# A change to a kernel

A Trainium2 kernel in raw Bass. Each change is traced through the code before it is run; then its result is given, and at the end why.

## The inputs

From the reference program:

~~~python
kernel_name = 'mk_prb_d1_jaxref_r4_a7c8ca'
~~~

The reference program's inputs, by name, type and shape:

~~~text
L0_attn_input_data: float32 [2, 2048, 256]
L0_attn_W1: float32 [256, 256]
L0_attn_bias1: float32 [256]
L0_attn_W2: float32 [256, 256]
L0_attn_bias2: float32 [256]
L0_attn_memory_weights: float32 [41, 256]
L0_ffn_weight: float32 [256, 256]
L0_ffn_alpha: float32 [1]
L0_ffn_bias: float32 [256]
~~~

## The kernel

This version passes the check below. Parts that the changes do not touch are left out, as marked.

~~~python
import concourse.bass as bass
from concourse import mybir
from contextlib import ExitStack
def fsmn_ternary_layer(nc, x_in, W1_in, b1_in, W2_in, b2_in, mw_in, w_in, alpha_in, bias_in,
                       ident_in, tapsum_in, out):
    f32 = mybir.dt.float32
    f32r = mybir.dt.float32r
    ALU = mybir.AluOpType
    ACT = mybir.ActivationFunctionType
    AX = mybir.AxisListType
    B, S, D = x_in.shape
    TAPS = mw_in.shape[0] - 1
    P = 128
    KH = D // P
    TILES = B * S // P
    CH = 4
    N = CH * P
    CHUNKS = TILES // CH
    CPB = CHUNKS // B
    L = 32
    Q = P // L
    NB = S // L
    LAGS = (TAPS + L - 2) // L + 1
    LEAD = LAGS - 1
    G = KH * L
    GS = 4
    SLOTS = 4
    USES = G // GS // SLOTS
    RUN = LAGS * L
    WROW = P
    assert L - 1 + RUN <= WROW
    C_TAPS, C_TAIL, C_SUM, C_MW0, C_B1, C_ALL = 0, TAPS, 2 * TAPS, 2 * TAPS + 1, 2 * TAPS + 2, 2 * TAPS + 3
    EPS = 1e-5
    WARM = 16
    FIRST = 3
    THRESH = 0.7 / (D * D)
    x_dram = x_in.rearrange("b (t p) c -> p (b t) c", p=P)
    out_dram = out.rearrange("b (t p) c -> p (b t) c", p=P)
    taps_dram = nc.dram_tensor("padded_taps", [Q, G, WROW], f32, kind="Internal")
    ctx = ExitStack()
    with ctx:
        def sb(name, shape, dt=f32):
            return ctx.enter_context(nc.sbuf_tensor(name, shape, dt))
        def sem(name):
            return ctx.enter_context(nc.semaphore(name))
        x = sb("x", [P, TILES, D])
        p = sb("p", [P, G, B, LEAD + NB])
        runs = sb("runs", [P, G, RUN])
        T = [sb(f"T{s}", [P, GS, LAGS, Q, L]) for s in range(SLOTS)]
        y = sb("y", [P, G, B * NB])
        yT0 = p[:, 0:L, :, :].rearrange("p g b n -> p (g b n)")[:, 0:B * S]
        yT1 = [sb(f"yT1_{j}", [P, N]) for j in range(2)]
        xn = [sb(f"xn{j}", [P, CH, D]) for j in range(2)]
        hi = [[sb(f"hi{j}{h}", [P, N], f32r) for h in range(KH)] for j in range(2)]
        lo = [[sb(f"lo{j}{h}", [P, N], f32r) for h in range(KH)] for j in range(2)]
        ffn = [sb(f"ffn{u}", [P, 2 * D]) for u in range(2)]
        stats = [sb(f"stats{j}", [P, CH, 6]) for j in range(2)]
        meanvar = [sb(f"meanvar{j}", [P, CH, 2]) for j in range(2)]
# ... lines 59 to 66 left out
        ones = sb("ones", [P, P])
        tapsum = sb("tapsum", [TAPS + 2, C_ALL])
        mw = sb("mw", [TAPS + 2, D])
        W1 = sb("W1", [P, KH, D])
        W2 = sb("W2", [P, KH, D])
        W1h, W1l = sb("W1h", [P, KH, D], f32r), sb("W1l", [P, KH, D], f32r)
        W2h, W2l = sb("W2h", [P, KH, D], f32r), sb("W2l", [P, KH, D], f32r)
        w, tern = (ffn[u][:, :].rearrange("p (h d) -> p h d", h=KH) for u in range(2))
        wneg = yT1[0][:, :].rearrange("p (h d) -> p h d", h=KH)
        wabs = sb("wabs", [P, 1])
        warm = sb("warm", [P, 1])
        wT = sb("wT", [P, KH, D], f32r)
        delta = sb("delta", [P, 2])
        alpha = sb("alpha", [P, 1])
        biases = sb("biases", [P, 2, D])
        taps = sb("taps", [P, KH, C_ALL])
        wpad = sb("wpad", [P, KH, WROW])
        xsums = sb("xsums", [P, KH, CHUNKS])
        xsum = sb("xsum", [P, KH, B])
# ... lines 86 to 88 left out
        constT = sb("constT", [P, KH, B, P])
        tail = sb("tail", [P, KH, TAPS])
        biasrow = sb("biasrow", [P, D])
        rows = sb("rows", [P, B, D])
        edge = sb("edge", [TAPS, D])
        def bank(name):
            return ctx.enter_context(nc.psum_tensor(name, [P, N], f32))
        xT_ps = [bank(f"xT_ps{h}") for h in range(KH)]
        pT_ps = [bank(f"pT_ps{h}") for h in range(KH)]
        o_ps = [bank(f"o_ps{u}") for u in range(2)]
        y_ps = [bank(f"y_ps{u}") for u in range(2)]
# ... lines 100 to 105 left out
        zeroed = sem("zeroed")
# ... lines 107 to 110 left out
        runs_loaded = sem("runs_loaded")
        T_built = [sem(f"T_built{s}") for s in range(SLOTS)]
        stats_done, agg_done, var_done, std_done = sem("stats_done"), sem("agg_done"), sem("var_done"), sem("std_done")
        rinv_done, newt_done, newt2_done, rstd_done = sem("rinv_done"), sem("newt_done"), sem("newt2_done"), sem("rstd_done")
# ... lines 115 to 119 left out
        pT_mm = [sem(f"pT_mm{h}") for h in range(KH)]
        p_done = [sem(f"p_done{h}") for h in range(KH)]
        o_mm = [sem(f"o_mm{u}") for u in range(2)]
        o_taken = [sem(f"o_taken{u}") for u in range(2)]
        ffn_added = [sem(f"ffn_added{u}") for u in range(2)]
        xsum_done, total_mm, const_a, const_done = sem("xsum_done"), sem("total_mm"), sem("const_a"), sem("const_done")
        constT_done, tail_done, rows_mm, edge_mm = sem("constT_done"), sem("tail_done"), sem("rows_mm"), sem("edge_mm")
        biasrow_done, rows_done, edge_done, rows_added, edge_added = (
            sem("biasrow_done"), sem("rows_done"), sem("edge_done"), sem("rows_added"), sem("edge_added"))
        y_mm = [sem(f"y_mm{u}") for u in range(2)]
        y_done = [sem(f"y_done{u}") for u in range(2)]
        first_half_used = sem("first_half_used")
        yT0_done, yT1_done = sem("yT0_done"), sem("yT1_done")
        yhi_done = [sem(f"yhi_done{h}") for h in range(KH)]
        ylo_done = [sem(f"ylo_done{h}") for h in range(KH)]
        out_done = [sem(f"out_done{u}") for u in range(2)]
        out_stored = sem("out_stored")
        ds = bass.ds
        chunk_tiles = lambda k, first=0, count=CH: ds(k * CH + first, count)
        turn = lambda k: k + 2
        block = ctx.enter_context(nc.Block())
        def build_T(engine, s, q, use):
            rows_q = slice(q * L, (q + 1) * L)
            engine.tensor_copy(T[s][rows_q, :, :, q, :],
                               runs[rows_q, ds(use * (SLOTS * GS) + s * GS, GS), :].rearrange("p g (l j) -> p g l j", j=L)
                               ).then_inc(T_built[s], 1)
        @block.sync
        def _(sp):
            def load_x(k):
                sp.dma_start(x[:, k * CH:(k + 1) * CH, :], x_dram[:, k * CH:(k + 1) * CH, :]).then_inc(x_loaded[k], 16)
            for u in range(2):
                sp.dma_start(x[:, 2 * u:2 * u + 2, :], x_dram[:, 2 * u:2 * u + 2, :]).then_inc(x0_loaded[u], 16)
            sp.dma_start(W1[:, :, :], W1_in.rearrange("(h p) c -> p h c", p=P)).then_inc(W1_loaded, 16)
            sp.dma_start(ident[:, :], ident_in).then_inc(ident_loaded, 16)
            load_x(1)
            sp.dma_start(w, w_in.rearrange("(h p) d -> p h d", p=P)).then_inc(w_loaded, 16)
            sp.dma_start(mw[0:TAPS + 1, :], mw_in).then_inc(mw_loaded, 16)
            sp.dma_start(mw[TAPS + 1:TAPS + 2, :], b1_in.rearrange("(a c) -> a c", a=1)).then_inc(mw_loaded, 16)
            sp.dma_start(tapsum[:, :], tapsum_in).then_inc(mw_loaded, 16)
            load_x(2)
            sp.dma_start(alpha[:, :], alpha_in.partition_broadcast(P)).then_inc(small_loaded, 16)
            sp.dma_start(biases[:, 0, :], b2_in.partition_broadcast(P)).then_inc(small_loaded, 16)
            sp.dma_start(biases[:, 1, :], bias_in.partition_broadcast(P)).then_inc(small_loaded, 16)
            for k in range(3, CHUNKS // 2):
                load_x(k)
            sp.wait_ge(wpad_done, 1)
            for q in range(Q):
                sp.dma_start(taps_dram[q, :, :].rearrange("(h r) x -> r h x", h=KH),
                             wpad[q * L:(q + 1) * L, :, :]).then_inc(taps_stored, 16)
            for k in range(CHUNKS // 2, CHUNKS):
                load_x(k)
            sp.wait_ge(taps_stored, 16 * Q)
            for q in range(Q):
                sp.dma_start(runs[q * L:(q + 1) * L, :, :],
                             bass.AP(tensor=taps_dram, offset=q * G * WROW, ap=[[1, L], [WROW, G], [1, RUN]])
                             ).then_inc(runs_loaded, 16)
            sp.dma_start(W2[:, :, :], W2_in.rearrange("(h p) c -> p h c", p=P)).then_inc(W2_loaded, 16)
            def store(k, u):
                sp.wait_ge(out_done[u], k + 1)
                sp.dma_start(out_dram[:, chunk_tiles(k, 2 * u, 2), :], x[:, chunk_tiles(k, 2 * u, 2), :]
                             ).then_inc(out_stored, 16)
            with sp.Fori(0, CHUNKS - 1) as k:
                for u in range(2):
                    store(k, u)
            store(CHUNKS - 1, 0)
            for t in range(2):
                sp.wait_ge(out_done[1], CHUNKS + t)
                sp.dma_start(out_dram[:, TILES - 2 + t, :], x[:, TILES - 2 + t, :]).then_inc(out_stored, 16)
            sp.wait_ge(out_stored, 16 * (2 * CHUNKS + 1))
        @block.gpsimd
        def _(pool):
            nc.gpsimd.memset(ones[:, :], 1.0).then_inc(zeroed, 1)
            nc.gpsimd.memset(wpad[:, :, :], 0.0).then_inc(zeroed, 1)
            nc.gpsimd.memset(p[:, :, :, 0:LEAD], 0.0).then_inc(zeroed, 1)
            for s in range(SLOTS):
                if s == SLOTS - 1:
                    pool.wait_ge(W1h_done, 1)
                    nc.gpsimd.tensor_tensor(W1l[:, :, :], W1[:, :, :], W1h[:, :, :].bitcast(f32),
                                            ALU.subtract).then_inc(W1l_done, 1)
                nc.gpsimd.memset(T[s][:, :, :, :, :], 0.0).then_inc(zeroed, 1)
            pool.wait_ge(delta_done, 2)
            nc.gpsimd.tensor_scalar(wneg, w, delta[:, 1:2], None, ALU.is_lt).then_inc(wneg_done, 1)
            pool.wait_ge(zeroed, 2)
            pool.wait_ge(taps_done, 1)
            nc.gpsimd.tensor_copy(wpad[:, :, L - 1:L - 1 + TAPS], taps[:, :, 0:TAPS]).then_inc(wpad_done, 1)
            pool.wait_ge(small_loaded, 16 * 3)
            nc.gpsimd.tensor_tensor(biasrow[:, :], biases[:, 0, :], biases[:, 1, :], ALU.add).then_inc(biasrow_done, 1)
            def add_ffn(k):
                for u in range(2):
                    pool.wait_ge(o_taken[u], k + 1)
                    at = x[:, chunk_tiles(k, 2 * u, 2), :]
                    nc.gpsimd.tensor_tensor(at, at, ffn[u][:, :].rearrange("p (t c) -> p t c", t=2),
                                            ALU.add).then_inc(ffn_added[u], 1)
            with pool.Fori(0, CHUNKS - 1) as k:
                add_ffn(k)
            pool.wait_ge(rows_done, 1)
            for b in range(B):
                with pool.Fori(0, 2 * CPB) as k:
                    at = x[:, ds(k * 2 + b * (2 * 2 * CPB), 2), :]
                    pool.wait_ge(ffn_added[1], CHUNKS - 1)
                    nc.gpsimd.tensor_tensor(at, at, rows[:, b:b + 1, :].to_broadcast([P, 2, D]),
                                            ALU.add).then_inc(rows_added, 1)
            pool.wait_ge(edge_done, 1)
            pool.wait_ge(rows_added, 2 * CHUNKS)
            for b in range(B):
                at = x[0:TAPS, b * CPB * CH, :]
                if b:
                    pool.wait_ge(edge_added, b)
                nc.gpsimd.tensor_tensor(at, at, edge[:, :], ALU.add).then_inc(edge_added, 1)
            add_ffn(CHUNKS - 1)
            def y_low(k, j):
                pool.wait_ge(yhi_done[0], k + 1)
                nc.gpsimd.tensor_tensor(lo[j][0][:, :], yT0[:, ds(k * N, N)], hi[j][0][:, :].bitcast(f32),
                                        ALU.subtract).then_inc(ylo_done[0], 1)
            with pool.Fori(0, CHUNKS // 2) as i:
                for j in range(2):
                    y_low(2 * i + j, j)
        @block.scalar
        def _(act):
            def root(n, j, tiles=slice(0, CH)):
                act.wait_ge(var_done, n)
                nc.scalar.activation(std[j][:, tiles], var[j][:, tiles], ACT.Sqrt).then_inc(std_done, 1)
            def normalise_tile(k, j, t):
                return nc.scalar.activation(xn[j][:, t, :], x[:, k * CH + t, :], ACT.Identity,
                                            bias=shift[j][:, t:t + 1], scale=rstd[j][:, t:t + 1])
            def normalise(k, j, reused):
                act.wait_ge(shift_done, turn(k))
                if reused:
                    act.wait_ge(xT_mm[KH - 1], k - 1)
                for t in range(CH):
                    last = normalise_tile(k, j, t)
                last.then_inc(xn_done, 1)
            def x_high(k, j, reused):
                for h in range(KH):
                    act.wait_ge(xT_mm[h], k + 1)
                    if reused and h == 0:
                        act.wait_ge(o_mm[1], k - 1)
                    nc.scalar.activation(hi[j][h][:, :], xT_ps[h][:, :], ACT.Copy,
                                         accum_out=xsums[:, h, ds(k, 1)]).then_inc(hi_done[h], 1)
            def take_ffn(k):
                for u in range(2):
                    act.wait_ge(o_mm[u], k + 1)
                    act.wait_ge(ffn_added[u], k)
                    nc.scalar.activation(ffn[u][:, :], o_ps[u][:, :], ACT.Copy,
                                         scale=alpha[:, 0:1]).then_inc(o_taken[u], 1)
            act.wait_ge(zeroed, 1)
            nc.scalar.activation(warm[:, :], ones[:, 0:1], ACT.Sqrt)
            root(1, 0, slice(0, 2))
            act.wait_ge(W1_loaded, 16)
            nc.scalar.activation(W1h[:, :, :], W1[:, :, :], ACT.Copy).then_inc(W1h_done, 1)
            root(2, 0, slice(2, CH))
            def normalise_first(k, j):
                act.wait_ge(shift_done, turn(k) if k else 1)
                if k >= 2:
                    act.wait_ge(xT_mm[KH - 1], k - 1)
                for t in range(2):
                    normalise_tile(k, j, t).then_inc(xn_first[0], 1)
            normalise_first(0, 0)
            act.wait_ge(w_loaded, 16)
            nc.scalar.activation(wneg, w, ACT.Abs, accum_out=wabs[:, 0:1]).then_inc(wabs_done, 1)
            x_high(0, 0, False)
            root(turn(1), 1)
            normalise_first(1, 1)
            x_high(1, 1, False)
            act.wait_ge(wT_mm, 1)
            nc.scalar.activation(wT[:, :, :], y_ps[1][:, :].rearrange("p (h o) -> p h o", h=KH),
                                 ACT.Copy).then_inc(wT_done, 1)
            root(turn(2), 0)
            normalise_first(2, 0)
            act.wait_ge(small_loaded, 16 * 3)
            take_ffn(0)
            def first_phase(k, j, more=2):
                if more >= 2:
                    root(turn(k + 2), j)
                if more >= 1:
                    x_high(k + 1, 1 - j, True)
                if more >= 2:
                    normalise(k + 2, j, True)
                take_ffn(k)
            first_phase(1, 1)
            with act.Fori(1, CHUNKS // 2 - 1) as i:
                for j in range(2):
                    first_phase(2 * i + j, j)
            first_phase(CHUNKS - 2, 0, more=1)
            act.wait_ge(W2_loaded, 16)
            nc.scalar.activation(W2h[:, :, :], W2[:, :, :], ACT.Copy).then_inc(W2h_done, 1)
            def take_y(i, s):
                act.wait_ge(y_mm[s % 2], i * (SLOTS // 2) + s // 2 + 1)
                nc.scalar.activation(y[:, ds(i * (SLOTS * GS) + s * GS, GS), :],
                                     y_ps[s % 2][:, :].rearrange("p (g n) -> p g n", g=GS),
                                     ACT.Copy).then_inc(y_done[s % 2], 1)
            def y_high_first(k, j):
                act.wait_ge(yT0_done, k + 1)
                nc.scalar.activation(hi[j][0][:, :], yT0[:, ds(k * N, N)], ACT.Copy).then_inc(yhi_done[0], 1)
            def y_high_second(k, j):
                act.wait_ge(yT1_done, k + 1)
                nc.scalar.activation(hi[j][1][:, :], yT1[j][:, :], ACT.Copy).then_inc(yhi_done[1], 1)
            with act.Fori(0, USES - 1) as i:
                for s in range(SLOTS):
                    take_y(i, s)
            take_ffn(CHUNKS - 1)
            for s in range(SLOTS):
                if s == 2:
                    for j in range(2):
                        act.wait_ge(o_mm[1], j + CHUNKS - 1)
                        y_high_first(j, j)
                take_y(USES - 1, s)
            for j in range(2):
                y_high_second(j, j)
            with act.Fori(1, CHUNKS // 2) as i:
                for j in range(2):
                    k = 2 * i + j
                    act.wait_ge(first_half_used, k - 1)
                    y_high_first(k, j)
                    act.wait_ge(o_mm[1], k + CHUNKS - 1)
                    y_high_second(k, j)
        @block.vector
        def _(dve):
            V = nc.vector
            def tile_statistics(k, j, tiles):
                for t in tiles:
                    V.bn_stats(stats[j][:, t, :], x[:, k * CH + t, :]).then_inc(stats_done, 1)
            def aggregate(k, j, tiles):
                dve.wait_ge(stats_done, k * CH + tiles[-1] + 1)
                for t in tiles:
                    last = V.bn_aggr(meanvar[j][:, t, :], stats[j][:, t, :])
                last.then_inc(agg_done, 1)
            def variance(n, j, tiles=slice(0, CH)):
                dve.wait_ge(agg_done, n)
                V.tensor_scalar(var[j][:, tiles], meanvar[j][:, tiles, 1], EPS, None, ALU.add).then_inc(var_done, 1)
            def statistics(k, j):
                dve.wait_ge(x_loaded[k], 16)
                tile_statistics(k, j, range(CH))
                aggregate(k, j, range(CH))
                variance(turn(k), j)
            def invert(n, j, tiles=slice(0, CH)):
                dve.wait_ge(std_done, n)
                V.reciprocal(rinv[j][:, tiles], std[j][:, tiles]).then_inc(rinv_done, 1)
            def newton_a(n, j, tiles=slice(0, CH)):
                dve.wait_ge(rinv_done, n)
                V.scalar_tensor_tensor(newt[j][:, tiles], rinv[j][:, tiles], -0.5, rinv[j][:, tiles],
                                       ALU.mult, ALU.mult).then_inc(newt_done, 1)
            def newton_b(n, j, tiles=slice(0, CH)):
                dve.wait_ge(newt_done, n)
                V.tensor_tensor(newt2[j][:, tiles], newt[j][:, tiles], var[j][:, tiles], ALU.mult).then_inc(newt2_done, 1)
            def newton_c(n, j, tiles=slice(0, CH)):
                dve.wait_ge(newt2_done, n)
                V.scalar_tensor_tensor(rstd[j][:, tiles], newt2[j][:, tiles], 1.5, rinv[j][:, tiles],
                                       ALU.add, ALU.mult).then_inc(rstd_done, 1)
            def shifts(n, j, tiles=slice(0, CH)):
                dve.wait_ge(rstd_done, n)
                V.scalar_tensor_tensor(shift[j][:, tiles], meanvar[j][:, tiles, 0], -1.0, rstd[j][:, tiles],
                                       ALU.mult, ALU.mult).then_inc(shift_done, 1)
            def x_low(k, j, h):
                dve.wait_ge(hi_done[h], k + 1)
                V.tensor_tensor(lo[j][h][:, :], xT_ps[h][:, :], hi[j][h][:, :].bitcast(f32),
                                ALU.subtract).then_inc(lo_done[h], 1)
            def to_filter_layout(k, h):
                dve.wait_ge(pT_mm[h], k + 1)
                dst = p[:, h * L:(h + 1) * L, ds(k // CPB, 1), ds((k % CPB) * (N // L) + LEAD, N // L)]
                V.transpose(dst.rearrange("p r b n -> p (b n) r"),
                            pT_ps[h][:, :].rearrange("p (n i) -> p n i", i=L)[:, :, ::-1]).then_inc(p_done[h], 1)
            def normalise_rest(k, j):
                dve.wait_ge(shift_done, turn(k))
                if k >= 2:
                    dve.wait_ge(xT_mm[KH - 1], k - 1)
                for t in range(2, CH):
                    V.tensor_scalar(xn[j][:, t, :], x[:, k * CH + t, :], rstd[j][:, t:t + 1], shift[j][:, t:t + 1],
                                    ALU.mult, ALU.add).then_inc(xn_first[1], 1)
            a, b = slice(0, 2), slice(2, CH)
            dve.wait_ge(x0_loaded[0], 16)
# ... lines 391 to 408 left out
            def invert_fully(k, j):
                invert(turn(k), j)
                newton_a(turn(k), j)
                newton_b(turn(k), j)
                newton_c(turn(k), j)
                shifts(turn(k), j)
            statistics(1, 1)
            dve.wait_ge(wsum_mm, 1)
            V.tensor_scalar(delta[:, 0:1], y_ps[1][:, 0:1], THRESH, None, ALU.mult).then_inc(delta_done, 1)
            V.tensor_scalar(delta[:, 1:2], y_ps[1][:, 0:1], -THRESH, None, ALU.mult).then_inc(delta_done, 1)
            x_low(0, 0, 0)
            x_low(0, 0, 1)
            invert_fully(1, 1)
            normalise_rest(1, 1)
            dve.wait_ge(taps_mm, 1)
            V.tensor_copy(taps[:, :, :], y_ps[0][:, 0:KH * C_ALL].rearrange("p (h c) -> p h c", h=KH)).then_inc(taps_done, 1)
            dve.wait_ge(wneg_done, 1)
            V.scalar_tensor_tensor(tern, w, delta[:, 0:1], wneg, ALU.is_gt, ALU.subtract).then_inc(tern_done, 1)
            to_filter_layout(0, 0)
            dve.wait_ge(x_loaded[2], 16)
# ... lines 429 to 437 left out
            def first_phase(k, j, more=2):
                if more >= 2:
                    statistics(k + 2, j)
                to_filter_layout(k, 0)
                if more >= 2:
                    invert(turn(k + 2), j)
                to_filter_layout(k, 1)
                if more >= 2:
                    newton_a(turn(k + 2), j)
                    newton_b(turn(k + 2), j)
                    newton_c(turn(k + 2), j)
                    shifts(turn(k + 2), j)
                if more >= 1:
                    x_low(k + 1, 1 - j, 0)
                    x_low(k + 1, 1 - j, 1)
            for k in range(1, CHUNKS - 2):
                first_phase(k, k % 2)
            dve.wait_ge(runs_loaded, 16 * Q)
            dve.wait_ge(zeroed, 3 + SLOTS)
            def build_slot(s, i):
                for q in range(Q):
                    build_T(V, s, q, i)
            build_slot(0, 0)
            first_phase(CHUNKS - 2, 0, more=1)
            build_slot(1, 0)
            V.tensor_reduce(xsum[:, :, :], xsums[:, :, :].rearrange("p h (b k) -> p h b k", b=B),
                            axis=AX.X, op=ALU.add).then_inc(xsum_done, 1)
            first_phase(CHUNKS - 1, 1, more=0)
            V.tensor_tensor(b1sum[:, :], taps[:, :, C_B1], taps[:, :, C_SUM], ALU.mult).then_inc(const_a, 1)
            for h in range(KH):
                last = V.tensor_scalar(tail[:, h, :], taps[:, h, C_TAIL:C_TAIL + TAPS], taps[:, h, C_B1:C_B1 + 1], None, ALU.mult)
            last.then_inc(tail_done, 1)
            dve.wait_ge(total_mm, 1)
            for h in range(KH):
                V.scalar_tensor_tensor(total[:, h, :], taps[:, h, C_B1:C_B1 + 1].to_broadcast([P, B]), float(S),
                                       xT_ps[0][:, B * h:B * h + B], ALU.mult, ALU.add).then_inc(const_a, 1)
            dve.wait_ge(const_a, 1 + KH)
            for h in range(KH):
                V.tensor_scalar(const[:, h, :], total[:, h, :], taps[:, h, C_MW0:C_MW0 + 1], b1sum[:, h:h + 1],
                                ALU.mult, ALU.add).then_inc(const_done, 1)
            dve.wait_ge(const_done, KH)
            V.tensor_copy(constT[:, :, :, :], const[:, :, :].unsqueeze(3).to_broadcast([P, KH, B, P])).then_inc(constT_done, 1)
            dve.wait_ge(rows_mm, 1)
            dve.wait_ge(biasrow_done, 1)
            for b in range(B):
                last = V.tensor_tensor(rows[:, b, :], xT_ps[1][:, b * D:(b + 1) * D], biasrow[:, :], ALU.add)
            last.then_inc(rows_done, 1)
            dve.wait_ge(edge_mm, 1)
            V.tensor_copy(edge[:, :], pT_ps[0][0:TAPS, 0:D]).then_inc(edge_done, 1)
            def from_filter_layout(dst, k, h):
                src = y[:, h * L:(h + 1) * L, ds(k * (N // L), N // L)].rearrange("p r n -> p n r")
                return V.transpose(dst.rearrange("p (n i) -> p n i", i=L), src)
            for s in range(2, SLOTS):
                build_slot(s, 0)
            def rebuild_slot(i, s):
                dve.wait_ge(y_mm[s % 2], (i - 1) * (SLOTS // 2) + s // 2 + 1)
                build_slot(s, i)
            assert USES // KH + 1 == USES - 1
            with dve.Fori(1, USES - 1) as i:
                for s in range(SLOTS):
                    rebuild_slot(i, s)
            dve.wait_ge(W2h_done, 1)
            V.tensor_tensor(W2l[:, :, :], W2[:, :, :], W2h[:, :, :].bitcast(f32), ALU.subtract).then_inc(W2l_done, 1)
            for u in range(2):
                dve.wait_ge(y_done[u], G // GS // KH // 2)
            for s in range(SLOTS):
                rebuild_slot(USES - 1, s)
                for k in range(s * CHUNKS // SLOTS, (s + 1) * CHUNKS // SLOTS):
                    from_filter_layout(yT0[:, ds(k * N, N)], k, 0).then_inc(yT0_done, 1)
            for u in range(2):
                dve.wait_ge(y_done[u], G // GS // 2)
            def y_transposed(k, j):
                if k >= 2:
                    dve.wait_ge(ylo_done[1], k - 1)
                from_filter_layout(yT1[j][:, :], k, 1).then_inc(yT1_done, 1)
            def y_low(k, j):
                dve.wait_ge(yhi_done[1], k + 1)
                V.tensor_tensor(lo[j][1][:, :], yT1[j][:, :], hi[j][1][:, :].bitcast(f32),
                                ALU.subtract).then_inc(ylo_done[1], 1)
            def finish(k, u):
                dve.wait_ge(o_mm[u], k + CHUNKS + 1)
                at = x[:, chunk_tiles(k, 2 * u, 2), :]
                V.tensor_tensor(at, out_ps[k % 2][u][:, :].rearrange("p (t c) -> p t c", t=2), at,
                                ALU.add).then_inc(out_done[u], 1)
            for k in range(2):
                y_transposed(k, k)
                y_low(k, k)
            y_transposed(2, 0)
            dve.wait_ge(rows_added, 2 * CHUNKS)
            dve.wait_ge(edge_added, B)
            for k in range(CHUNKS - 1):
                finish(k, 0)
                if k + 3 < CHUNKS:
                    y_transposed(k + 3, (k + 3) % 2)
                finish(k, 1)
                if k + 2 < CHUNKS:
                    y_low(k + 2, k % 2)
            for u in range(2):
                dve.wait_ge(ffn_added[u], CHUNKS)
            finish(CHUNKS - 1, 0)
            for t in range(2):
                dve.wait_ge(o_mm[1], 2 * CHUNKS + t)
                at = x[:, TILES - 2 + t, :]
                V.tensor_tensor(at, last_ps[:, :] if t else out_ps[(CHUNKS - 1) % 2][1][:, 0:D], at,
                                ALU.add).then_inc(out_done[1], 1)
        @block.tensor
        def _(pe):
            mm = nc.tensor.matmul
            def transposes(k, j):
                pe.wait_ge(xn_done, k - FIRST + 1)
                for h in range(KH):
                    pe.wait_ge(lo_done[h], k)
                    for t in range(CH):
                        last = nc.tensor.transpose(xT_ps[h][:, t * P:(t + 1) * P], xn[j][:, t, h * P:(h + 1) * P], ident[:, :])
                    last.then_inc(xT_mm[h], 1)
            def project(k, j, halves=range(KH)):
                for h in halves:
                    pe.wait_ge(p_done[h], k)
                    hs = slice(h * P, (h + 1) * P)
                    for d in range(KH):
                        if h == 0:
                            pe.wait_ge(hi_done[d], k + 1)
                        mm(pT_ps[h][:, :], W1h[:, d, hs], hi[j][d][:, :], start=(d == 0), stop=False)
                        mm(pT_ps[h][:, :], W1l[:, d, hs], hi[j][d][:, :], start=False, stop=False)
                    for d in range(KH):
                        if h == 0:
                            pe.wait_ge(lo_done[d], k + 1)
                        last = mm(pT_ps[h][:, :], W1h[:, d, hs], lo[j][d][:, :], start=False, stop=(d == KH - 1))
                    last.then_inc(pT_mm[h], 1)
            def feed_forward(k, j, pairs=range(2)):
                for u in pairs:
                    pe.wait_ge(o_taken[u], k)
                    for t in range(2):
                        cols = slice((2 * u + t) * P, (2 * u + t + 1) * P)
                        for d in range(KH):
                            mm(o_ps[u][:, t * D:(t + 1) * D], hi[j][d][:, cols], wT[:, d, :], start=(d == 0), stop=False)
                            last = mm(o_ps[u][:, t * D:(t + 1) * D], lo[j][d][:, cols], wT[:, d, :],
                                      start=False, stop=(d == KH - 1))
                    last.then_inc(o_mm[u], 1)
            pe.wait_ge(zeroed, 1)
            for _ in range(WARM):
                mm(y_ps[1][:, 0:P], ones[:, :], ones[:, :], start=True, stop=True)
            pe.wait_ge(ident_loaded, 16)
            def first_transposes(k, j):
                for t in (0, 2, 1, 3):
                    pe.wait_ge(xn_first[t // 2], 2 * k + t % 2 + 1)
                    for h in range(KH):
                        if t == 0 and k > 0:
                            pe.wait_ge(lo_done[h], k)
                        last = nc.tensor.transpose(xT_ps[h][:, t * P:(t + 1) * P], xn[j][:, t, h * P:(h + 1) * P], ident[:, :])
                        if t == CH - 1:
                            last.then_inc(xT_mm[h], 1)
# ... lines 590 to 598 left out
            def first_phase(k, j):
                project(k, j)
                transposes(k + 1, 1 - j)
                feed_forward(k, j)
# ... lines 603 to 628 left out
            def filter_slot(i, s):
                pe.wait_ge(T_built[s], Q * (i + 1))
                pe.wait_ge(y_done[s % 2], i * (SLOTS // 2) + s // 2)
                for g in range(GS):
                    for lag in range(LAGS):
                        moving = p[:, ds(i * (SLOTS * GS) + s * GS + g, 1), :, LEAD - lag:LEAD - lag + NB]
                        last = mm(y_ps[s % 2][:, g * B * NB:(g + 1) * B * NB], T[s][:, g, lag, :, :].rearrange("p q j -> p (q j)"),
                                  moving.rearrange("p g b n -> p (g b) n"), start=(lag == 0), stop=(lag == LAGS - 1))
                last.then_inc(y_mm[s % 2], 1)
            pe.wait_ge(taps_done, 1)
            for h in range(KH):
                pe.wait_ge(p_done[h], CHUNKS)
            pe.wait_ge(zeroed, 3 + SLOTS)
            filter_slot(0, 0)
            pe.wait_ge(W2_loaded, 16)
            pe.wait_ge(constT_done, 1)
            pe.wait_ge(tail_done, 1)
            for b in range(B):
                for h in range(KH):
                    last = mm(xT_ps[1][:, b * D:(b + 1) * D], constT[:, h, b, :], W2[:, h, :], start=(h == 0), stop=(h == KH - 1))
            last.then_inc(rows_mm, 1)
            for h in range(KH):
                last = mm(pT_ps[0][0:TAPS, 0:D], tail[:, h, :], W2[:, h, :], start=(h == 0), stop=(h == KH - 1))
            last.then_inc(edge_mm, 1)
            for s in range(1, SLOTS):
                filter_slot(0, s)
            with pe.Fori(1, USES - 1) as i:
                for s in range(SLOTS):
                    filter_slot(i, s)
            feed_forward(CHUNKS - 1, 1)
            for s in range(SLOTS):
                filter_slot(USES - 1, s)
            pe.wait_ge(W2l_done, 1)
            pe.wait_ge(rows_done, 1)
            def output_half(k, j, h, reused=True, final=False):
                pe.wait_ge(yhi_done[h], k + 1)
                pe.wait_ge(ylo_done[h], k + 1)
                for u in range(2):
                    if h == 0 and reused:
                        pe.wait_ge(out_done[u], k - 1)
                    for t in range(2):
                        cols = slice((2 * u + t) * P, (2 * u + t + 1) * P)
                        alone = final and u == 1 and t == 1
                        dst = last_ps[:, :] if alone else out_ps[j][u][:, t * D:(t + 1) * D]
                        mm(dst, hi[j][h][:, cols], W2h[:, h, :], start=(h == 0 and (t == 0 or alone)), stop=False,
                           skip_group_check=True)
                        mm(dst, hi[j][h][:, cols], W2l[:, h, :], start=False, stop=False, skip_group_check=True)
# ... lines 676 to 696 left out
_INS = ["L0_attn_input_data", "L0_attn_W1", "L0_attn_bias1", "L0_attn_W2", "L0_attn_bias2",
        "L0_attn_memory_weights", "L0_ffn_weight", "L0_ffn_alpha", "L0_ffn_bias"]
def _constants(taps):
    import numpy as np
    m = np.zeros((taps + 2, 2 * taps + 3), np.float32)
# ... lines 702 to 711 left out
def kernel(**inputs):
# ... lines 713 to 718 left out
    for name, a in [(n, inputs[n]) for n in _INS] + list(consts.items()):
        a = np.ascontiguousarray(a)
        arrays[f"in_{name}_dram"] = a
        args.append(nc.dram_tensor(f"in_{name}_dram", a.shape, mybir.dt.from_np(a.dtype), kind="ExternalInput").ap())
    shape = inputs["L0_attn_input_data"].shape
    args.append(nc.dram_tensor("out_dram", shape, mybir.dt.float32, kind="ExternalOutput").ap())
# ... lines 725 to 728 left out
~~~

## The check

Each version is built for the chip and then run in the instruction-level simulator with its race detector on. The run must end, and the outputs must be finite and agree with the reference within bounds. A version can fail by a data race, a semaphore race, a deadlock, NaN or inf, wrong values, a read of memory that it has not written, or a refusal by the build. The simulator fills memory that was never written with NaN and refuses most reads of bytes that still belong to an earlier tile. The race detector takes semaphore waits and drains, with what follows from them, as order. Queue order serves between TensorE's matmuls and transposes, except in the row-tile case below; on another engine it does not order a compute instruction's write after an earlier compute instruction's read, whatever the distance. It also counts as data races, when nothing orders them, two engines on one PSUM bank and 32-partition quadrant, reads included; two matmuls from different row tiles of one tiling mode into one bank and quadrant; and two Pool instructions in which different Q7 cores both read or both write the same 16 partitions, the cores being counted from each operand's start partition. A wait on an engine's compute instruction covers its earlier compute instructions. Most reads of SBUF or PSUM bytes last written under another tensor's name are refused, padding included.

## Change 1, to the kernel above

~~~diff
--- before.py
+++ after.py
@@ -20,15 +20,17 @@
     L = 32
     Q = P // L
     NB = S // L
-    LAGS = (TAPS + L - 2) // L + 1
+    LAGS = 2
+    LATE = TAPS - 1 - L
     LEAD = LAGS - 1
     G = KH * L
     GS = 4
+    DVE_Q = 3
     SLOTS = 4
     USES = G // GS // SLOTS
     RUN = LAGS * L
-    WROW = P
-    assert L - 1 + RUN <= WROW
+    WROW = RUN + L
+    assert 0 <= LATE < L
     C_TAPS, C_TAIL, C_SUM, C_MW0, C_B1, C_ALL = 0, TAPS, 2 * TAPS, 2 * TAPS + 1, 2 * TAPS + 2, 2 * TAPS + 3
     EPS = 1e-5
     WARM = 16
@@ -47,9 +49,10 @@
         p = sb("p", [P, G, B, LEAD + NB])
         runs = sb("runs", [P, G, RUN])
         T = [sb(f"T{s}", [P, GS, LAGS, Q, L]) for s in range(SLOTS)]
+        ends = sb("ends", [P, KH, B * NB, LATE])
+        late = sb("late", [P, KH, B * NB, LATE])
         y = sb("y", [P, G, B * NB])
-        yT0 = p[:, 0:L, :, :].rearrange("p g b n -> p (g b n)")[:, 0:B * S]
-        yT1 = [sb(f"yT1_{j}", [P, N]) for j in range(2)]
+        yT = [p[:, h * L:(h + 1) * L, :, :].rearrange("p g b n -> p (g b n)")[:, 0:B * S] for h in range(KH)]
         xn = [sb(f"xn{j}", [P, CH, D]) for j in range(2)]
         hi = [[sb(f"hi{j}{h}", [P, N], f32r) for h in range(KH)] for j in range(2)]
         lo = [[sb(f"lo{j}{h}", [P, N], f32r) for h in range(KH)] for j in range(2)]
@@ -72,7 +75,7 @@
         W1h, W1l = sb("W1h", [P, KH, D], f32r), sb("W1l", [P, KH, D], f32r)
         W2h, W2l = sb("W2h", [P, KH, D], f32r), sb("W2l", [P, KH, D], f32r)
         w, tern = (ffn[u][:, :].rearrange("p (h d) -> p h d", h=KH) for u in range(2))
-        wneg = yT1[0][:, :].rearrange("p (h d) -> p h d", h=KH)
+        wneg = y[:, 0:KH * D // (B * NB), :].rearrange("p (h e) n -> p h (e n)", h=KH)
         wabs = sb("wabs", [P, 1])
         warm = sb("warm", [P, 1])
         wT = sb("wT", [P, KH, D], f32r)
@@ -129,7 +132,10 @@
         y_mm = [sem(f"y_mm{u}") for u in range(2)]
         y_done = [sem(f"y_done{u}") for u in range(2)]
         first_half_used = sem("first_half_used")
-        yT0_done, yT1_done = sem("yT0_done"), sem("yT1_done")
+        ends_done = [sem(f"ends_done{h}") for h in range(KH)]
+        late_done = sem("late_done")
+        turned = [sem(f"turned{h}") for h in range(KH)]
+        yT_done = [sem(f"yT_done{h}") for h in range(KH)]
         yhi_done = [sem(f"yhi_done{h}") for h in range(KH)]
         ylo_done = [sem(f"ylo_done{h}") for h in range(KH)]
         out_done = [sem(f"out_done{u}") for u in range(2)]
@@ -138,11 +144,14 @@
         chunk_tiles = lambda k, first=0, count=CH: ds(k * CH + first, count)
         turn = lambda k: k + 2
         block = ctx.enter_context(nc.Block())
-        def build_T(engine, s, q, use):
+        def build_T(copy, s, q, use):
             rows_q = slice(q * L, (q + 1) * L)
-            engine.tensor_copy(T[s][rows_q, :, :, q, :],
-                               runs[rows_q, ds(use * (SLOTS * GS) + s * GS, GS), :].rearrange("p g (l j) -> p g l j", j=L)
-                               ).then_inc(T_built[s], 1)
+            copy(T[s][rows_q, :, :, q, :],
+                 runs[rows_q, ds(use * (SLOTS * GS) + s * GS, GS), :].rearrange("p g (l j) -> p g l j", j=L)
+                 ).then_inc(T_built[s], 1)
+        def add_late(engine, h, k):
+            first = yT[h][:, ds(k * N, N)].rearrange("p (n i) -> p n i", i=L)[:, :, 0:LATE]
+            engine.tensor_tensor(first, first, late[:, h, ds(k * (N // L), N // L), :], ALU.add).then_inc(yT_done[h], 1)
         @block.sync
         def _(sp):
             def load_x(k):
@@ -191,6 +200,7 @@
             nc.gpsimd.memset(ones[:, :], 1.0).then_inc(zeroed, 1)
             nc.gpsimd.memset(wpad[:, :, :], 0.0).then_inc(zeroed, 1)
             nc.gpsimd.memset(p[:, :, :, 0:LEAD], 0.0).then_inc(zeroed, 1)
+            nc.gpsimd.memset(late[:, :, :, :], 0.0).then_inc(zeroed, 1)
             for s in range(SLOTS):
                 if s == SLOTS - 1:
                     pool.wait_ge(W1h_done, 1)
@@ -229,10 +239,15 @@
             add_ffn(CHUNKS - 1)
             def y_low(k, j):
                 pool.wait_ge(yhi_done[0], k + 1)
-                nc.gpsimd.tensor_tensor(lo[j][0][:, :], yT0[:, ds(k * N, N)], hi[j][0][:, :].bitcast(f32),
+                nc.gpsimd.tensor_tensor(lo[j][0][:, :], yT[0][:, ds(k * N, N)], hi[j][0][:, :].bitcast(f32),
                                         ALU.subtract).then_inc(ylo_done[0], 1)
-            with pool.Fori(0, CHUNKS // 2) as i:
+            for j in range(2):
+                y_low(j, j)
+            pool.wait_ge(yT_done[1], 2)
+            with pool.Fori(1, CHUNKS // 2) as i:
                 for j in range(2):
+                    pool.wait_ge(turned[1], 2 * i + j + 1)
+                    add_late(nc.gpsimd, 1, 2 * i + j)
                     y_low(2 * i + j, j)
         @block.scalar
         def _(act):
@@ -262,6 +277,12 @@
                     act.wait_ge(ffn_added[u], k)
                     nc.scalar.activation(ffn[u][:, :], o_ps[u][:, :], ACT.Copy,
                                          scale=alpha[:, 0:1]).then_inc(o_taken[u], 1)
+            def take_ends(k):
+                for h in range(KH):
+                    act.wait_ge(p_done[h], k + 1)
+                    nc.scalar.activation(ends[:, h, ds(k * (N // L), N // L), :],
+                                         pT_ps[h][:, :].rearrange("p (n i) -> p n i", i=L)[:, :, L - LATE:L],
+                                         ACT.Copy).then_inc(ends_done[h], 1)
             act.wait_ge(zeroed, 1)
             nc.scalar.activation(warm[:, :], ones[:, 0:1], ACT.Sqrt)
             root(1, 0, slice(0, 2))
@@ -286,6 +307,7 @@
                                  ACT.Copy).then_inc(wT_done, 1)
             root(turn(2), 0)
             normalise_first(2, 0)
+            take_ends(0)
             act.wait_ge(small_loaded, 16 * 3)
             take_ffn(0)
             def first_phase(k, j, more=2):
@@ -295,12 +317,14 @@
                     x_high(k + 1, 1 - j, True)
                 if more >= 2:
                     normalise(k + 2, j, True)
+                take_ends(k)
                 take_ffn(k)
             first_phase(1, 1)
             with act.Fori(1, CHUNKS // 2 - 1) as i:
                 for j in range(2):
                     first_phase(2 * i + j, j)
             first_phase(CHUNKS - 2, 0, more=1)
+            take_ends(CHUNKS - 1)
             act.wait_ge(W2_loaded, 16)
             nc.scalar.activation(W2h[:, :, :], W2[:, :, :], ACT.Copy).then_inc(W2h_done, 1)
             def take_y(i, s):
@@ -309,14 +333,22 @@
                                      y_ps[s % 2][:, :].rearrange("p (g n) -> p g n", g=GS),
                                      ACT.Copy).then_inc(y_done[s % 2], 1)
             def y_high_first(k, j):
-                act.wait_ge(yT0_done, k + 1)
-                nc.scalar.activation(hi[j][0][:, :], yT0[:, ds(k * N, N)], ACT.Copy).then_inc(yhi_done[0], 1)
+                act.wait_ge(yT_done[0], k + 1)
+                nc.scalar.activation(hi[j][0][:, :], yT[0][:, ds(k * N, N)], ACT.Copy).then_inc(yhi_done[0], 1)
             def y_high_second(k, j):
-                act.wait_ge(yT1_done, k + 1)
-                nc.scalar.activation(hi[j][1][:, :], yT1[j][:, :], ACT.Copy).then_inc(yhi_done[1], 1)
+                act.wait_ge(yT_done[1], k + 1)
+                nc.scalar.activation(hi[j][1][:, :], yT[1][:, ds(k * N, N)], ACT.Copy).then_inc(yhi_done[1], 1)
+            def build(i, s):
+                if i is not None:
+                    act.wait_ge(y_mm[s % 2], (i - 1) * (SLOTS // 2) + s // 2 + 1)
+                for q in range(DVE_Q, Q):
+                    build_T(nc.scalar.copy, s, q, 0 if i is None else i)
+            for s in range(2, SLOTS):
+                build(None, s)
             with act.Fori(0, USES - 1) as i:
                 for s in range(SLOTS):
                     take_y(i, s)
+                    build(i + 1, s)
             take_ffn(CHUNKS - 1)
             for s in range(SLOTS):
                 if s == 2:
@@ -453,10 +485,10 @@
             for k in range(1, CHUNKS - 2):
                 first_phase(k, k % 2)
             dve.wait_ge(runs_loaded, 16 * Q)
-            dve.wait_ge(zeroed, 3 + SLOTS)
+            dve.wait_ge(zeroed, 4 + SLOTS)
             def build_slot(s, i):
-                for q in range(Q):
-                    build_T(V, s, q, i)
+                for q in range(DVE_Q if i or s >= 2 else Q):
+                    build_T(V.tensor_copy, s, q, i)
             build_slot(0, 0)
             first_phase(CHUNKS - 2, 0, more=1)
             build_slot(1, 0)
@@ -484,51 +516,74 @@
             last.then_inc(rows_done, 1)
             dve.wait_ge(edge_mm, 1)
             V.tensor_copy(edge[:, :], pT_ps[0][0:TAPS, 0:D]).then_inc(edge_done, 1)
-            def from_filter_layout(dst, k, h):
+            def add_late_tap(h, m):
+                tap = taps[:, h, L + 1 + m:L + 2 + m]
+                src = ends[:, h, 0:B * NB - 2, LATE - 1 - m:LATE]
+                dst = late[:, h, 2:B * NB, 0:m + 1]
+                if m == LATE - 1:
+                    dve.wait_ge(ends_done[h], CHUNKS)
+                    V.tensor_scalar(dst, src, tap, None, ALU.mult).then_inc(late_done, 1)
+                else:
+                    dve.wait_ge(late_done, h * LATE + LATE - 1 - m)
+                    V.scalar_tensor_tensor(dst, src, tap, dst, ALU.mult, ALU.add).then_inc(late_done, 1)
+            def from_filter_layout(h, k):
                 src = y[:, h * L:(h + 1) * L, ds(k * (N // L), N // L)].rearrange("p r n -> p n r")
-                return V.transpose(dst.rearrange("p (n i) -> p n i", i=L), src)
-            for s in range(2, SLOTS):
-                build_slot(s, 0)
+                V.transpose(yT[h][:, ds(k * N, N)].rearrange("p (n i) -> p n i", i=L), src).then_inc(turned[h], 1)
+            def add_late_here(h, k):
+                dve.wait_ge(turned[h], k + 1)
+                add_late(V, h, k)
             def rebuild_slot(i, s):
                 dve.wait_ge(y_mm[s % 2], (i - 1) * (SLOTS // 2) + s // 2 + 1)
                 build_slot(s, i)
-            assert USES // KH + 1 == USES - 1
-            with dve.Fori(1, USES - 1) as i:
+            for s in range(2, SLOTS):
+                build_slot(s, 0)
+            late_taps = [(h, m) for h in range(KH) for m in reversed(range(LATE))]
+            for i in range(1, USES - 1):
                 for s in range(SLOTS):
                     rebuild_slot(i, s)
+                    for h, m in late_taps[:2]:
+                        add_late_tap(h, m)
+                    late_taps = late_taps[2:]
             dve.wait_ge(W2h_done, 1)
             V.tensor_tensor(W2l[:, :, :], W2[:, :, :], W2h[:, :, :].bitcast(f32), ALU.subtract).then_inc(W2l_done, 1)
             for u in range(2):
                 dve.wait_ge(y_done[u], G // GS // KH // 2)
+            dve.wait_ge(late_done, KH * LATE)
+            for b in range(1, B):
+                V.memset(late[:, :, b * NB:b * NB + 2, :], 0.0).then_inc(late_done, 1)
+            dve.wait_ge(late_done, KH * LATE + B - 1)
             for s in range(SLOTS):
                 rebuild_slot(USES - 1, s)
-                for k in range(s * CHUNKS // SLOTS, (s + 1) * CHUNKS // SLOTS):
-                    from_filter_layout(yT0[:, ds(k * N, N)], k, 0).then_inc(yT0_done, 1)
+                chunks = range(s * CHUNKS // SLOTS, (s + 1) * CHUNKS // SLOTS)
+                for k in chunks:
+                    from_filter_layout(0, k)
+                for k in chunks:
+                    add_late_here(0, k)
             for u in range(2):
                 dve.wait_ge(y_done[u], G // GS // 2)
-            def y_transposed(k, j):
-                if k >= 2:
-                    dve.wait_ge(ylo_done[1], k - 1)
-                from_filter_layout(yT1[j][:, :], k, 1).then_inc(yT1_done, 1)
             def y_low(k, j):
                 dve.wait_ge(yhi_done[1], k + 1)
-                V.tensor_tensor(lo[j][1][:, :], yT1[j][:, :], hi[j][1][:, :].bitcast(f32),
+                V.tensor_tensor(lo[j][1][:, :], yT[1][:, ds(k * N, N)], hi[j][1][:, :].bitcast(f32),
                                 ALU.subtract).then_inc(ylo_done[1], 1)
             def finish(k, u):
                 dve.wait_ge(o_mm[u], k + CHUNKS + 1)
                 at = x[:, chunk_tiles(k, 2 * u, 2), :]
                 V.tensor_tensor(at, out_ps[k % 2][u][:, :].rearrange("p (t c) -> p t c", t=2), at,
                                 ALU.add).then_inc(out_done[u], 1)
-            for k in range(2):
-                y_transposed(k, k)
-                y_low(k, k)
-            y_transposed(2, 0)
+            from_filter_layout(1, 0)
+            add_late_here(1, 0)
+            from_filter_layout(1, 1)
+            add_late_here(1, 1)
+            y_low(0, 0)
+            from_filter_layout(1, 2)
+            y_low(1, 1)
+            from_filter_layout(1, 3)
             dve.wait_ge(rows_added, 2 * CHUNKS)
             dve.wait_ge(edge_added, B)
             for k in range(CHUNKS - 1):
                 finish(k, 0)
-                if k + 3 < CHUNKS:
-                    y_transposed(k + 3, (k + 3) % 2)
+                if k + 4 < CHUNKS:
+                    from_filter_layout(1, k + 4)
                 finish(k, 1)
                 if k + 2 < CHUNKS:
                     y_low(k + 2, k % 2)
@@ -552,7 +607,7 @@
                     last.then_inc(xT_mm[h], 1)
             def project(k, j, halves=range(KH)):
                 for h in halves:
-                    pe.wait_ge(p_done[h], k)
+                    pe.wait_ge(ends_done[h], k)
                     hs = slice(h * P, (h + 1) * P)
                     for d in range(KH):
                         if h == 0:
@@ -638,7 +693,7 @@
             pe.wait_ge(taps_done, 1)
             for h in range(KH):
                 pe.wait_ge(p_done[h], CHUNKS)
-            pe.wait_ge(zeroed, 3 + SLOTS)
+            pe.wait_ge(zeroed, 4 + SLOTS)
             filter_slot(0, 0)
             pe.wait_ge(W2_loaded, 16)
             pe.wait_ge(constT_done, 1)
@@ -647,6 +702,7 @@
                 for h in range(KH):
                     last = mm(xT_ps[1][:, b * D:(b + 1) * D], constT[:, h, b, :], W2[:, h, :], start=(h == 0), stop=(h == KH - 1))
             last.then_inc(rows_mm, 1)
+            pe.wait_ge(ends_done[0], CHUNKS)
             for h in range(KH):
                 last = mm(pT_ps[0][0:TAPS, 0:D], tail[:, h, :], W2[:, h, :], start=(h == 0), stop=(h == KH - 1))
             last.then_inc(edge_mm, 1)
~~~

### Trace

1. The diff, hunk by hunk.
 - Constants: `LAGS = 2`, new `LATE = TAPS - 1 - L`, `DVE_Q = 3`, `WROW = RUN + L`.
 - Buffers: new `ends` and `late`; `yT0` and `yT1` become `yT[h]`, both in `p`; `wneg` moves into `y`.
 - Semaphores: new `ends_done[h]`, `late_done`, `turned[h]`, `yT_done[h]`.
 - `build_T` takes a copy function; new `add_late`.
 - Pool: memset of `late`; two peeled `y_low`; the loop adds `late` for chunks 2 and up.
 - Activation: `take_ends`, `build`, and reads of `yT[1]` by chunk.
 - Vector: `zeroed` target, split `build_slot`, late taps, batch-edge memset, reordered tail.
 - Tensor: `project` waits `ends_done`; `zeroed` target; an extra wait before the edge matmul.

2. Sizes. KH=2 goes with D=256. `y_ps` of 512 columns split by `GS` gives B*NB=128, and `xT_ps[1]` holding B*D columns fits B=2, so NB=64, S=2048, TILES=32, CHUNKS=8, CPB=4, G=64, USES=4. TAPS is 40: `TAPS = mw_in.shape[0] - 1`, and the memory weights are [41, 256]. The old `L - 1 + RUN <= WROW` allows at most 3 lags, hence TAPS up to 65; the new assert needs 33 to 64.

3. Is the lag algebra right? `T[lag][r][j]` is `wpad[r + 32*lag + j]`, and rows are reversed (r=31-i), so it holds tap 32*lag+j-i. Two lags omit only lag 2: tap 33+m times input i=31-m+j of block n-2, for j<=m. `ends` index is i-(32-LATE) = LATE-1-m+j, which is `LATE - 1 - m:LATE`, length m+1, against `late[:, h, 2:B * NB, 0:m + 1]`. The tap column is `L + 1 + m` = 33+m. All agree. `pT_ps[h]` and `yT[h]` both carry channel h*128+p on partitions, so the layouts match.

4. Coverage of `late`. m=LATE-1 comes first (`reversed`) and overwrites every j for n>=2. Blocks 0 and 1 stay zero from Pool. Blocks 64 and 65 would receive batch 0's ends; `V.memset(late[:, :, b * NB:b * NB + 2, :], 0.0)` clears them after `late_done` reaches 2*LATE. Chunk slices k*16 to k*16+15 end at 127.

5. Are all late taps issued? Loops i=1,2 over four slots take two each: 16 places for 2*LATE taps. LATE up to 8 (TAPS up to 41) fits; above that `wait_ge(late_done, KH * LATE)` would hang. With TAPS 40, LATE is 7, and the 14 taps fit the two-per-slot pacing. The chain wait `h * LATE + LATE - 1 - m` equals the number of predecessors: h=0, m=LATE-2 gives 1; h=1, m=0 gives 2*LATE-1.

6. `wpad` rows: RUN=64, WROW=96. The largest read is 31+63=94. The copy ends at 31+TAPS, at most 95. In bounds.

7. Space per partition: minus 4096 (`yT1`), 512 (`p`), 8192 (`runs`), 8192 (`T`), 256 (`wpad`), which is -21248; plus 2048*LATE, 16384 at LATE=8. It shrinks.

8. `take_ends(k)` reads `pT_ps[h]`. Could it collide with another engine on the bank? It waits `p_done[h]` >= k+1, so the Vector transpose is over; `project(k+1)` waits `ends_done[h]` >= k+1. For the edge matmul into `pT_ps[0]`, `pe.wait_ge(ends_done[0], CHUNKS)` stands in front. `out_ps` is in unseen lines, but output matmuls wait for `yhi_done`, posted by Activation much later than `take_ends(7)`.

9. Does the new Activation wait make a cycle? Phase k: Tensor does `project(k)`, needing `ends_done` k from phase k-1, then `transposes(k+1)`. Vector transposes chunk k, then finishes `shift` for k+2. Activation does root, `x_high(k+1)`, `normalise(k+2)`, and only then `take_ends(k)`. Nothing before it needs `project(k+1)`. At k=0 it follows `normalise_first(2, 0)`; Tensor's start is partly left out, but the work it waits on (`xT_mm` 2, `wT_mm`) belongs ahead of `project(1)`. At k=7 it needs Vector's `first_phase(7)`, preceded by loads and memsets independent of Activation's later work. No cycle in printed lines.

10. Activation's `build` reads `runs` and writes `T` with no wait on `runs_loaded` or `zeroed`. Unordered? Vector waits `runs_loaded` 64 and `zeroed` 8 before `first_phase(7)`, whose `p_done` reaches 8; `take_ends(7)` waited for that. Ordered. Pool posts ones, wpad, p, late, four `T`: 8 = 4+SLOTS.

11. `T_built[s]`. Use 0: slots 0 and 1 get four from Vector; slots 2 and 3 get three plus Activation's one. Uses 1 to 3 get 3+1; Activation's i+1 runs 1 to 3. Could three Vector increments of a later use fill an absent Activation one? Vector's next rebuild waits `y_mm`, which needs Tensor past `4*(i+1)`. Only the full set satisfies each wait. The same `y_mm` orders both overwrites after Tensor's reads. Rows 0:96 and 96:128 are disjoint, with three free dimensions per operand, legal for an Activation copy. Python `i` in Vector makes `if i or s >= 2` evaluable.

12. `wneg` in `y[:, 0:4]`: written by Activation, then Pool (after `delta_done`, behind `wabs_done`), read by Vector for `tern`. The first `take_y` waits `y_mm`, behind `T_built`, which Vector posts later than `tern`. Same tensor name throughout.

13. `yT` inside `p`: 32*2*65=4160 columns per half, 4096 used, no overlap between halves. `yT[0]` is written after `y_done` 4 each (uses 0 and 1, groups 0 to 31); `yT[1]` after 8 each. Tensor's remaining reads are elsewhere or over.

14. `yT[1]` handoff. Vector posts `yT_done[1]` 1 and 2; Pool waits 2 before it posts 3 to 8, so the increments have one order. Pool's add waits `turned[1]` >= k+1, which also covers the Vector writes of `late`. Activation waits `yT_done[1]`, and Vector `y_low` waits `yhi_done[1]`. The removed `ylo_done[1]` wait guarded reuse of `yT1[j]`; now every chunk has its own columns. `lo[j][1]` reuse follows `finish(k, 1)`. Pool operands all start at partition 0, so each core keeps its partitions.

15. Tail deadlock? Pool at k=2,3 needs `turned` 3 and 4, both issued before `finish(0,0)`, after `y_low(0,0)` and `y_low(1,1)`, which need only Activation's `y_high_second`. Pool at k=4 needs `finish(0,0)`. Tensor's first half k+2 waits `out_done` k+1, so `finish(k)` needs at most Pool's k+1, whose transpose came after `finish(k-3)`. Middle trip k=3: `finish(3)` needs at most Pool 4, from `finish(0)`. Last: k+4=7 at k=3. `y_low(k+2)` after `finish(k,1)` needs Pool k+2, already turned. It runs.

16. In-place add on `yT[0]`: `add_late_here` waits `turned[0]` >= k+1, and Activation at slot 2 needs `yT_done[0]` 2, posted after slot 0.

17. Weighing. No fault appears in printed lines. The riskiest new access is Pool's in-place add on `yT[1]`, closed by `pool.wait_ge(turned[1], 2 * i + j + 1)` and `yT_done[1]`. Left over is the unseen Tensor start. The forecast is a pass.

Verdict before the run: it passes the check (chance of passing: 84 in 100).

### Result

The version passed the check.

## Why change 1 passed

A near version failed with a data race:

~~~text
PsumBankConflict: PSUM bank conflict (core 0): PE WRITE(pT_ps0) and the earlier Activation READ(pT_ps0) both use PSUM bank 2, partitions 0-31, and nothing orders them: the earlier instruction is Activation instruction #84 and engine PE is only synchronized with Activation instructions through #81.
Prior Instruction I-550 : ACT Activation wait:S[p_done0]>=8 out=[dt.float32@ends_set+784:[[1792, 128], [1, 112]]] in=[dt.float32@pT_ps0_set+25:[[512, 128], [32, 16], [1, 7]], 0, 1, 0] func=ActivationFunctionType.Copy  update:S[ends_done0]++1
[cut]
~~~

From that version to this one:

~~~diff
--- before.py
+++ after.py
@@ -703,4 +703,5 @@
                     last = mm(xT_ps[1][:, b * D:(b + 1) * D], constT[:, h, b, :], W2[:, h, :], start=(h == 0), stop=(h == KH - 1))
             last.then_inc(rows_mm, 1)
+            pe.wait_ge(ends_done[0], CHUNKS)
             for h in range(KH):
                 last = mm(pT_ps[0][0:TAPS, 0:D], tail[:, h, :], W2[:, h, :], start=(h == 0), stop=(h == KH - 1))
~~~

The most exposed spot is bank `pT_ps[0]`. In the kernel before the change its only reader in the projection phase was Vector's transpose, and `pe.wait_ge(p_done[h], CHUNKS)` ordered the edge matmul after it. The change adds Activation as a second reader through `take_ends`, and `p_done` says nothing about that reader, because Activation itself waits on it.

`project(k)` is covered by its new wait on `ends_done[h]`, but no `project` follows chunk 7. The edge matmul is the next printed writer. In the near version its earlier waits left PE synchronized only through Activation #81, while the last read of `pT_ps0` is #84. The message identifies that read: `S[p_done0]>=8`, input rows `[32, 16],[1, 7]`, output offset 784 = 7·16·7, so chunk 7 with `LATE` 7.

The added `pe.wait_ge(ends_done[0], CHUNKS)` waits for exactly that instruction's increment to 8. The edge matmul writes no `pT_ps[1]`, so half 1 needs no such wait there.

The rule comes from the message and the check: two engines on one bank and quadrant, reads included, need an order. The PSUM page of the Trainium skill gives the same rule for hardware and calls a violation a `PSUM_COLLISION`. The present version has been run only in the simulator; its behaviour on a chip is not run.

The trace in hindsight. The forecast was right. Step 8 decided it: it named Activation's new read of `pT_ps[h]`, the wait in `project`, and the separate wait before the edge matmul. One detail of step 15 is false: `from_filter_layout(1, 2)`, which posts `turned[1]` 3, is issued before `y_low(1, 1)`, not after it; both transposes still precede `finish(0, 0)`, so its conclusion stands. The recount agrees: 4096+512+8192+8192+256 = 21248 bytes per partition removed before `ends` and `late` are added, 16 places for late taps, `zeroed` reaching 8, and 4096 of 4160 columns used.

The near message gives seven late columns, so `LATE` is 7 and `TAPS` is 40. So 14 taps fit in 16 places. The pass settles step 9's start phase in the simulator. Steps 8, 9 and 15 leaned on left-out lines for `out_ps`, Tensor's start and part of `output_half`.

To carry over. When a change gives a PSUM bank a second reader on another engine, list every later writer of that bank, including a one-off matmul that reuses it after the loop, and check that each is ordered after the new reader's read, by a wait on its semaphore or through later work that is itself ordered after that read; the old reader's semaphore alone does not do this when the new reader itself waits on it.
